# A change to a kernel

A Trainium2 kernel in Tile for eight cores. Each change is traced through the code before it is run; then its result is given, and at the end why.

## The inputs

From the reference program:

~~~python
kernel_name = 'mk_conv_seq_d1_conv_nhwc512_r4_debddf'
~~~

The reference program's inputs, by name, type and shape, before any split over the cores:

~~~text
x: bfloat16 [32, 56, 56, 128]
L0_conv_norm1_g: bfloat16 [128]
L0_conv_norm1_b: bfloat16 [128]
L0_conv_qkv_w: bfloat16 [384, 128]
L0_conv_qkv_b: bfloat16 [384]
L0_conv_rel_pos_table: bfloat16 [169, 16]
L0_conv_proj_w: bfloat16 [128, 128]
L0_conv_proj_b: bfloat16 [128]
L0_conv_norm2_g: bfloat16 [128]
L0_conv_norm2_b: bfloat16 [128]
L0_conv_fc1_w: bfloat16 [512, 128]
L0_conv_fc1_b: bfloat16 [512]
L0_conv_fc2_w: bfloat16 [128, 512]
L0_conv_fc2_b: bfloat16 [128]
~~~

## The kernel

This version passes the check below.

~~~python
import numpy as np
import ml_dtypes
import concourse.bass as bass
from concourse import mybir
from concourse.replica_groups import PhysicalAddress
from concourse.libnrt import get_dma_mask_from_physical, logical_to_physical_core_id
BF = mybir.dt.bfloat16
F32 = mybir.dt.float32
AF = mybir.ActivationFunctionType
OP = mybir.AluOpType
ET = mybir.EngineType
PSUM = bass.MemoryType.PSUM
DRAM = bass.MemoryType.DRAM
SCALE = 8 ** -0.5
EPS = 1e-5
SHIFT = 40.0
ZLO = 2.0 ** -86
ZHI = 2.0 ** 38
ZLN = 24
NSTRIP = 16
NX = 13
def input_shard_spec():
    return {}
def _consts():
    f = {}
    ident = np.eye(128)
    f["ident"] = ident
    pq = np.zeros((128, 112))
    for img in range(2):
        for r in range(7):
            for w in range(8):
                pq[64 * img + r * 8 + w, 56 * img + w * 7 + r] = 1
    f["permt"] = pq
    po = np.zeros((128, 98))
    for c in range(2):
        for k in range(49):
            po[64 * c + k, k * 2 + c] = 1
    f["permo"] = po
    db = np.zeros((128, 2, 128))
    bc = np.zeros((128, 64))
    pk = np.zeros((128, 128))
    for g in range(2):
        bc[64 * g + 53, :49] = 1
        for k in range(49):
            j, r = k // 7, k % 7
            db[(6 - j) * 7 + (6 - r), g, 64 * g + k] = 1
            bc[64 * g + k, k] = 1
            bc[64 * g + 49 + (2 if r >= 4 else 0) + (1 if j >= 4 else 0), k] = 1
        for h in range(8):
            for d in range(8):
                pk[(g * 8 + h) * 8 + d, g * 64 + d * 8 + h] = 1
    f["dsel"] = db.reshape(128, 256)
    f["bc"] = bc
    f["permqk"] = pk
    mk = np.zeros((4, 4, 8, 49))
    for i in range(4):
        for k in range(49):
            j, r = k // 7, k % 7
            dj = (j >= 4) != bool(i & 1)
            dr = (r >= 4) != bool(i & 2)
            mk[i, 1, :, k] = -100 if dj else 0
            mk[i, 2, :, k] = -100 if dr else 0
            mk[i, 3, :, k] = -100 if dj or dr else 0
    mk = np.concatenate([mk.reshape(4, 4 * 392), np.full((1, 4 * 392), -SHIFT)], 0)
    order = ["ident", "permt", "permo", "dsel", "bc", "permqk"]
    offs, o = {}, 0
    for n in order:
        offs[n] = (o, f[n].shape[1])
        o += f[n].shape[1]
    big = np.concatenate([f[n] for n in order], 1)
    b = ml_dtypes.bfloat16
    return big.astype(b), offs, np.ascontiguousarray(mk).astype(b)
def kernel(tc, ins, outs):
    nc = tc.nc
    out = outs[0]
    x = ins["x"]
    P = {k[3:]: v for k, v in ins.items() if k.startswith("L0_")}
    P = {k.replace("conv_", ""): v for k, v in P.items()}
    big_np, offs, mk_np = _consts()
    big_d = nc.inline_tensor(big_np, name="kbig")
    mk_d = nc.inline_tensor(mk_np, name="kmk")
    with (
        tc.tile_pool(name="cst", bufs=1) as cst,
        tc.tile_pool(name="wk", bufs=2) as wk,
        tc.tile_pool(name="grp", bufs=5) as grp,
        tc.tile_pool(name="sps", bufs=2, space=PSUM) as sps,
        tc.tile_pool(name="mps", bufs=2, space=PSUM) as mps,
        tc.tile_pool(name="dr", bufs=1, space=DRAM) as dr,
    ):
        nc.scalar.preload_act_table_set("natural_log_exp_and_others")
        def mm_tile():
            return mps.tile([128, 1024], F32, name="mm")
        def s_tile():
            return sps.tile([128, 2, 512], F32, name="S")
        C = cst.tile([128, big_np.shape[1]], BF, name="C")
        nc.scalar.dma_start(out=C[:], in_=big_d[:, :])
        def cc(n):
            o, w = offs[n]
            return C[:, o:o + w]
        ident, permt, permo, dsel, bc, permqk = [cc(n) for n in ["ident", "permt", "permo", "dsel", "bc", "permqk"]]
        X = [cst.tile([128, 7, 128], BF, name=f"X{i}") for i in range(NX)]
        pid = nc.sync.partition_id()
        xflat = x.rearrange("n h w c -> n (h w c)")
        def load(s, parts=(0, 1)):
            ip, wh = s // 8, s % 8
            fl = X[s % NX][:].rearrange("p j c -> p (j c)")
            for part in parts:
                for i in range(2):
                    sel = bass.ds(pid * 4 + (ip * 2 + i), 1)
                    segs = [(64 * i, 7, 7 * wh + 3, False)] if wh < 7 else [(64 * i, 4, 52, True), (64 * i + 32, 3, 0, False)]
                    for pp, n, row0, last in segs:
                        base = row0 * 7168 + 384
                        k = n * 8 - 1 if last else n * 8 + 8
                        if part == 0:
                            nc.sync.dma_start(
                                out=fl[pp:pp + k, :],
                                in_=xflat[sel, base:base + k * 896].rearrange("o (p f) -> (o p) f", f=896))
                            if last:
                                nc.sync.dma_start(
                                    out=fl[pp + k:pp + k + 1, 0:512],
                                    in_=xflat[sel, base + k * 896:base + k * 896 + 512])
                        else:
                            nc.sync.dma_start(out=fl[pp + 7:pp + n * 8:8, 512:896],
                                              in_=x[sel, row0:row0 + n, 0:3, :].rearrange("o r w c -> (o r) (w c)"))
        load(0, (0,))
        load(1, (0,))
        load(0, (1,))
        load(1, (1,))
        HT = [cst.tile([128, 4, 7, 128], BF, name=f"HT{i}") for i in range(2)]
        raw = HT[0][:].rearrange("p a b c -> p (a b c)")
        Wqkv = raw[:, 0:384].rearrange("p (a c) -> p a c", c=128)
        nc.scalar.dma_start(out=Wqkv, in_=P["qkv_w"].rearrange("(a p) c -> p a c", p=128))
        Wpn = raw[:, 384:512]
        nc.scalar.dma_start(out=Wpn, in_=P["proj_w"][:, :])
        W1n = raw[:, 512:1024].rearrange("p (a c) -> p a c", c=128)
        nc.scalar.dma_start(out=W1n, in_=P["fc1_w"].rearrange("(a p) c -> p a c", p=128))
        W2n = raw[:, 1024:1536]
        nc.scalar.dma_start(out=W2n, in_=P["fc2_w"][:, :])
        VR = cst.tile([32, 128], BF, name="VR")
        nc.vector.memset(VR[:], 0.0)
        r0 = 0
        vrow = {}
        for n in ["norm1_g", "norm1_b", "qkv_b", "proj_b", "norm2_g", "norm2_b", "fc1_b", "fc2_b"]:
            k = P[n].shape[0] // 128
            nc.gpsimd.dma_start(out=VR[r0:r0 + k, :], in_=P[n].rearrange("(a c) -> a c", c=128))
            vrow[n] = r0
            r0 += k
        TB = raw[0:49, 1536:2320].rearrange("p (a b c) -> p a b c", a=7, b=7)
        tab = P["rel_pos_table"]
        for jj in range(7):
            src = bass.AP(tab, jj * 16, [[13 * 16, 7], [13 * 16, 7], [1, 112]])
            nc.gpsimd.dma_start(out=TB[jj * 7:(jj + 1) * 7].rearrange("p a b c -> p a (b c)"), in_=src)
        KT = [cst.tile([128, 800], BF, name=f"KT{i}") for i in range(3)]
        QT = [cst.tile([128, 2, 8, 392], BF, name=f"QT{i}") for i in range(3)]
        for i in range(3):
            nc.gpsimd.memset(KT[i][:, 784:800], 0.0)
        for i in range(3):
            (nc.gpsimd if i else nc.vector).memset(QT[i][:].rearrange("p i h n -> p (i h n)").bitcast(F32), 0.0)
        BQ = cst.tile([128, 4, 392], BF, name="BQ")
        Vc = cst.tile([128, 32], F32, name="Vc")
        Vb = cst.tile([128, 32], BF, name="Vb")
        p = mm_tile()
        nc.tensor.matmul(p[:, 0:32], VR[:], ident[0:32, 0:32], start=True, stop=True)
        nc.vector.tensor_copy(Vc[:], p[:, 0:32])
        nc.vector.tensor_copy(Vb[:], Vc[:])
        def col(n, i=0):
            return Vc[:, vrow[n] + i:vrow[n] + i + 1]
        def colb(n, i=0):
            return Vb[:, vrow[n] + i:vrow[n] + i + 1]
        epsc = cst.tile([128, 1], F32, name="epsc")
        nc.vector.memset(epsc[:], EPS)
        ZA = cst.tile([128, 2 * NSTRIP, 2, 16, 2], F32, name="ZA")
        FR = cst.tile([128, 8, 2], F32, name="FR")
        FL = cst.tile([128, 2], F32, name="FL")
        FB = cst.tile([128, 2], F32, name="FB")
        FC = cst.tile([128, 1], F32, name="FC")
        FD = cst.tile([1, 1], mybir.dt.int32, name="FD")
        onec = cst.tile([128, 2], F32, name="onec")
        for t in (FR, FL, onec):
            nc.vector.memset(t[:], 1.0)
        mhalf = cst.tile([128, 7], F32, name="mhalf")
        nc.vector.memset(mhalf[:], -0.5)
        zsh = cst.tile([128, 1], F32, name="zsh")
        nc.vector.memset(zsh[:], ZLN * float(np.log(2.0)))
        ones = cst.tile([1, 128], BF, name="ones")
        nc.vector.memset(ones[:], 1.0)
        WT = cst.tile([128, 3, 128], BF, name="WT")
        p = mm_tile()
        for a in range(3):
            nc.tensor.matmul(p[:, a * 128:(a + 1) * 128], Wqkv[:, a, :], permqk if a < 2 else ident, start=True, stop=True)
        nc.vector.tensor_copy(WT[:], p[:, 0:384].rearrange("p (a c) -> p a c", c=128))
        WQ = cst.tile([128, 128], BF, name="WQ")
        WK = cst.tile([128, 128], BF, name="WK")
        WV = cst.tile([128, 128], BF, name="WV")
        nc.vector.tensor_scalar(WQ[:], WT[:, 0, :], col("norm1_g"), SCALE, OP.mult, OP.mult)
        nc.vector.tensor_scalar(WK[:], WT[:, 1, :], col("norm1_g"), None, OP.mult)
        nc.vector.tensor_scalar(WV[:], WT[:, 2, :], col("norm1_g"), None, OP.mult)
        bq = cst.tile([128, 1], F32, name="bq")
        bv = cst.tile([128, 1], BF, name="bv")
        p = mm_tile()
        nc.tensor.matmul(p[:, 0:1], WT[:, 0, :], colb("norm1_b"), start=True, stop=False)
        nc.tensor.matmul(p[:, 0:1], permqk, colb("qkv_b", 0), start=False, stop=True)
        nc.tensor.matmul(p[:, 1:2], WT[:, 2, :], colb("norm1_b"), start=True, stop=True)
        nc.vector.tensor_scalar(bq[:], p[:, 0:1], SCALE, None, OP.mult)
        nc.vector.tensor_scalar(bv[:], p[:, 1:2], col("qkv_b", 2), None, OP.add)
        WPT = cst.tile([128, 128], BF, name="WPT")
        p = mm_tile()
        nc.tensor.matmul(p[:, 0:128], Wpn, ident, start=True, stop=True)
        nc.vector.tensor_copy(WPT[:], p[:, 0:128])
        pb = cst.tile([128, 128], BF, name="pb")
        b2 = cst.tile([128, 128], BF, name="b2")
        rows2 = cst.tile([1, 2, 128], BF, name="rows2")
        nc.scalar.dma_start(out=rows2[:, 0, :], in_=P["proj_b"].rearrange("(a c) -> a c", c=128))
        nc.scalar.dma_start(out=rows2[:, 1, :], in_=P["fc2_b"].rearrange("(a c) -> a c", c=128))
        bvr = cst.tile([128, 128], BF, name="bvr")
        nc.vector.tensor_scalar(bvr[:], ident, 0.0, bv[:, 0:1], OP.mult, OP.add)
        p = mm_tile()
        nc.tensor.matmul(p[:, 0:128], bvr[:], WPT[:], start=True, stop=False)
        nc.tensor.matmul(p[:, 0:128], ones[:], rows2[:, 0, :], start=False, stop=True)
        nc.tensor.matmul(p[:, 512:640], ones[:], rows2[:, 1, :], start=True, stop=True)
        nc.vector.tensor_copy(pb[:], p[:, 0:128])
        nc.vector.tensor_copy(b2[:], p[:, 512:640])
        W1T = cst.tile([128, 4, 128], BF, name="W1T")
        W1R = cst.tile([128, 4, 128], BF, name="W1R")
        p = mm_tile()
        for a in range(4):
            nc.tensor.matmul(p[:, a * 128:(a + 1) * 128], W1n[:, a, :], ident, start=True, stop=True)
        nc.vector.tensor_copy(W1R[:], p[:, 0:512].rearrange("p (a c) -> p a c", c=128))
        nc.vector.tensor_scalar(W1T[:], W1R[:], col("norm2_g"), None, OP.mult)
        b1 = cst.tile([128, 4], F32, name="b1")
        p = mm_tile()
        for a in range(4):
            nc.tensor.matmul(p[:, a:a + 1], W1R[:, a, :], colb("norm2_b"), start=True, stop=True)
        nc.vector.tensor_tensor(b1[:], p[:, 0:4], Vc[:, vrow["fc1_b"]:vrow["fc1_b"] + 4], OP.add)
        W2T = cst.tile([128, 4, 128], BF, name="W2T")
        p = mm_tile()
        for a in range(4):
            nc.tensor.matmul(p[:, a * 128:(a + 1) * 128], W2n[:, a * 128:(a + 1) * 128], ident, start=True, stop=True)
        nc.scalar.activation(W2T[:], p[:, 0:512].rearrange("p (a c) -> p a c", c=128), AF.Copy)
        p = mm_tile()
        for g in range(2):
            nc.tensor.matmul(p[:, 0:392], dsel[0:49, g * 128:(g + 1) * 128],
                             TB[:, :, :, g * 8:g * 8 + 8].rearrange("k r j f -> k f j r"), start=(g == 0), stop=(g == 1))
        nc.vector.tensor_copy(BQ[:], p[:, 0:392].unsqueeze(1).to_broadcast([128, 4, 392]))
        for g in range(2):
            nc.sync.dma_start(out=BQ[64 * g + 49:64 * g + 54].rearrange("p t n -> p (t n)"), in_=mk_d[:, :])
        VA = [cst.tile([128, 8, 16, 18], BF, name=f"VA{i}") for i in range(4)]
        for i, t in enumerate(VA):
            (nc.vector if i < 2 else nc.gpsimd).memset(t[:].rearrange("p a b c -> p (a b c)").bitcast(F32), 0.0)
            nc.gpsimd.memset(t[0:49, :, :, 16:17], 1.0)
            nc.gpsimd.memset(t[64:113, :, :, 17:18], 1.0)
        PT = [cst.tile([128, 8 * 784 + 16], BF, name=f"PT{i}") for i in range(2)]
        for t in PT:
            nc.gpsimd.memset(t[:, 8 * 784:], 1.0)
        OT = [[cst.tile([128, 400], BF, name=f"OT{i}_{g}") for g in range(2)] for i in range(2)]
        for t in OT:
            for u in t:
                nc.gpsimd.memset(u[:, 392:], 0.0)
        for t in HT:
            nc.gpsimd.memset(t[:, :, :, 56:64], 0.0)
        land = dr.tile([8, 2, 2, 8, 56, 896], BF, name="land", addr_space="Local")
        res = dr.tile([2, 2, 8, 56, 896], BF, name="res", addr_space="Local")
        def ln_stats(src, st):
            for j in range(7):
                nc.vector.bn_stats(st[0:120, j, :], src[0:120, j, :])
        def ln_small(st, n, tag):
            d = wk.tile([128, 4, n], F32, name="sd" + tag)
            me, mo, ve, vo = st[0:120, :, 1], st[0:120, :, 4], st[0:120, :, 2], st[0:120, :, 5]
            d0, d1, d2, d3 = [d[0:120, i, :] for i in range(4)]
            nc.vector.tensor_tensor(d0, me, mo, OP.subtract)
            nc.vector.tensor_tensor(d1, ve, vo, OP.add)
            nc.vector.tensor_tensor(d2, me, mo, OP.add)
            nc.vector.scalar_tensor_tensor(d0, d0, 32.0, d0, OP.mult, OP.mult)
            nc.vector.tensor_tensor(d1, d1, d0, OP.add)
            return d
        def ln_rstd(d):
            d0, d1, d2, d3 = [d[0:120, i, :] for i in range(4)]
            nc.scalar.activation(d1, d1, AF.Ln, bias=epsc[0:120], scale=1.0 / 128)
            nc.scalar.activation(d1, d1, AF.Exp, scale=-0.5)
            nc.vector.scalar_tensor_tensor(d3, d2, -0.5, d1, OP.mult, OP.mult)
        def ln_norm(src, dst, d, o, eng=None):
            for j in range(7):
                (eng or nc.gpsimd).tensor_scalar(dst[0:120, j, :], src[0:120, j, :], d[0:120, 1, o + j:o + j + 1],
                                        d[0:120, 3, o + j:o + j + 1], OP.mult, OP.add)
        ln1 = {}
        def ln1_batch(strips):
            n = len(strips)
            st = wk.tile([128, 7 * n, 6], F32, name=f"sta{n}")
            for i, s in enumerate(strips):
                ln_stats(X[s % NX], st[:, 7 * i:7 * i + 7, :])
            d = ln_small(st, 7 * n, f"a{n}")
            for i, s in enumerate(strips):
                ln1[s] = (d, 7 * i)
            return d
        yT_, y_, x1_, xb_, z_, O_, d2_, y2_, y2T_ = {}, {}, {}, {}, {}, {}, {}, {}, {}
        late, hold = [], [False]
        def defer(f):
            if hold[0]:
                late.append(f)
            else:
                f()
        def flush():
            while late:
                late.pop(0)()
        def a_norm(s):
            y = wk.tile([128, 7, 128], BF, name="y")
            d, o = ln1.pop(s)
            ln_norm(X[s % NX], y, d, o, nc.vector if s < 2 else None)
            y_[s] = y
        def a_tr(s):
            y = y_.pop(s)
            p = mm_tile()
            for j in range(7):
                nc.tensor.matmul(p[:, j * 128:j * 128 + 112], y[0:120, j, :], permt[0:120, :], start=True, stop=True)
            yT = wk.tile([128, 16, 49], BF, name="yT")
            nc.vector.tensor_copy(yT[:].rearrange("p v (j r) -> p j v r", r=7),
                                  p[:, 0:896].rearrange("p (j t) -> p j t", t=128)[:, :, 0:112].rearrange("p j (v r) -> p j v r", r=7))
            yT_[s] = yT
        def a_q(s):
            yT = yT_[s]
            p = mm_tile()
            for i in range(2):
                nc.tensor.matmul(p[:, i * 512:i * 512 + 392], WQ[:], yT[:, 8 * i:8 * i + 8, :], start=True, stop=True)
            Qd = wk.tile([128, 2, 392], BF, name="Qd")
            nc.vector.tensor_scalar(Qd[:], p[:].rearrange("p (i n) -> p i n", n=512)[:, :, 0:392], bq[:, 0:1], None, OP.add)
            for h in range(8):
                eng = nc.scalar if s == 0 and h % 2 else nc.sync
                eng.dma_start(out=QT[s % 3][h::8, :, h, :], in_=Qd[h::8])
        def a_k(s):
            yT = yT_[s]
            KTt = KT[s % 3]
            p = mm_tile()
            for i in range(2):
                nc.tensor.matmul(p[:, i * 512:i * 512 + 392], WK[:], yT[:, 8 * i:8 * i + 8, :], start=True, stop=True)
            pv = p[:].rearrange("p (i n) -> p i n", n=512)[:, :, 0:392]
            defer(lambda: nc.scalar.activation(KTt[:, 0:784].rearrange("p (i n) -> p i n", i=2), pv, AF.Copy))
        def a_v(s):
            yT = yT_.pop(s)
            VAt = VA[s % 4]
            p = mm_tile()
            for w in range(8):
                for i in range(2):
                    nc.tensor.matmul(p[64 * i:64 * i + 49, w * 128:(w + 1) * 128], yT[:, 8 * i + w, :], WV[:], start=True, stop=True)
            for i in range(2):
                dst = VAt[64 * i:64 * i + 49].rearrange("p w f e -> p (w f) e")[:, :, 8 * i:8 * i + 8]
                src = p[64 * i:64 * i + 49, :].rearrange("p (b d) -> p b d", d=8)
                if i == 0:
                    e0 = nc.vector.tensor_copy(dst, src)
                else:
                    def fin(dst=dst, src=src, e0=e0):
                        e1 = nc.scalar.activation(dst, src, AF.Copy)
                        tc.declare_no_dep(e1.ins, e0.ins, reason="disjoint partitions")
                    defer(fin)
        S_ = {}
        def b_s(s, w):
            St = s_tile()
            ty = (2 if s % 8 == 7 else 0) + (1 if w == 7 else 0)
            for g in range(2):
                for i in range(2):
                    nc.tensor.matmul(St[64 * i:64 * i + 64, g, 0:392],
                                     KT[s % 3][64 * g:64 * g + 64, i * 392 + w * 49:i * 392 + w * 49 + 64],
                                     QT[s % 3][64 * g:64 * g + 64, i, :, w * 49:w * 49 + 49], start=True, stop=False)
            for g in range(2):
                for i in range(2):
                    nc.tensor.matmul(St[64 * i:64 * i + 64, g, 0:392], bc[64 * g:64 * g + 64, :],
                                     BQ[64 * g:64 * g + 64, ty], start=False, stop=True)
            S_[s, w] = St
        def b_exp(s, w):
            St = S_.pop((s, w))
            nc.scalar.activation(PT[s % 2][0:113, w * 784:(w + 1) * 784].rearrange("p (g n) -> p g n", g=2),
                                 St[0:113, :, 0:392], AF.Exp)
        def c_pv(s, t):
            p = mm_tile()
            for a2 in range(2):
                for f in range(16):
                    for c in range(2):
                        w = 4 * t + 2 * a2 + c
                        nc.tensor.matmul(p[64 * c:64 * c + 64, a2 * 512 + f * 18:a2 * 512 + f * 18 + 18],
                                         PT[s % 2][0:113, w * 784 + f * 49:w * 784 + f * 49 + 64],
                                         VA[s % 4][0:113, w, f, :], start=True, stop=True)
            z_[s, t] = p
        zl_ = {}
        def c_clamp(s, t):
            p = z_[s, t]
            pv = p[0:113].rearrange("p (a n) -> p a n", a=2)[:, :, 0:288].rearrange("p a (f e) -> p a f e", e=18)
            nc.vector.tensor_scalar(ZA[0:113, 2 * s + t], pv[:, :, :, 16:18], ZHI, ZLO, OP.min, OP.max)
        def c_ln(s, t):
            zl = wk.tile([128, 2, 16, 2], F32, name="zl")
            zc = ZA[:, 2 * s + t]
            nc.scalar.activation(zl[0:113], zc[0:113], AF.Ln, scale=2.0 ** ZLN)
            zl_[s, t] = zl
        def c_z(s, t):
            p = z_.pop((s, t))
            zl = zl_.pop((s, t))
            pv = p[0:113].rearrange("p (a n) -> p a n", a=2)[:, :, 0:288].rearrange("p a (f e) -> p a f e", e=18)
            zi = wk.tile([128, 2, 16, 2], F32, name="zi")
            nc.scalar.activation(zi[0:113], zl[0:113], AF.Exp, scale=-1.0, bias=zsh[0:113, 0:1])
            if t == 0:
                O_[s] = wk.tile([128, 2, 2, 2, 16, 8], BF, name="Oq")
            O = O_[s]
            for a2 in range(2):
                nc.vector.tensor_tensor(O[0:113, t, a2].rearrange("p i f d -> p f i d"),
                                        pv[:, a2, :, 0:16].rearrange("p f (i d) -> p f i d", i=2),
                                        zi[0:113, a2].unsqueeze(3).to_broadcast([113, 16, 2, 8]), OP.mult)
        def c_tr(s):
            O = O_.pop(s)
            p = mm_tile()
            for i in range(2):
                for a in range(4):
                    nc.tensor.matmul(p[:, i * 512 + a * 128:i * 512 + a * 128 + 98],
                                     O[0:113, a // 2, a % 2, i].rearrange("p f d -> p (f d)"), permo[0:113, :], start=True, stop=True)
            Ot = OT[s % 2]
            for i in range(2):
                dst = Ot[i][:, 0:392].rearrange("p (n a c) -> p a n c", a=4, c=2)
                src = p[:, i * 512:(i + 1) * 512].rearrange("p (a n) -> p a n", a=4)[:, :, 0:98].rearrange("p a (n c) -> p a n c", c=2)
                if i == 0:
                    e0 = nc.vector.tensor_copy(dst, src)
                else:
                    def fin(dst=dst, src=src, e0=e0):
                        e1 = nc.scalar.activation(dst, src, AF.Copy)
                        tc.declare_no_dep(e1.ins, e0.ins, reason="disjoint")
                    defer(fin)
        def c_xb(s):
            xb = X[s % NX]
            nc.gpsimd.tensor_tensor(xb[0:120], X[s % NX][0:120], pb[0:120].unsqueeze(1).to_broadcast([120, 7, 128]), OP.add)
            xb_[s] = xb
        def c_proj(s):
            Ot = OT[s % 2]
            pj = mm_tile()
            for j in range(7):
                for i in range(2):
                    nc.tensor.matmul(pj[64 * i:64 * i + 64, j * 128:(j + 1) * 128],
                                     Ot[i][:, j * 56:j * 56 + 64], WPT[:], start=True, stop=True)
            x1 = X[s % NX]
            nc.vector.tensor_tensor(x1[0:120], pj[0:120, 0:896].rearrange("p (j c) -> p j c", c=128), xb_.pop(s)[0:120], OP.add)
            x1_[s] = x1
        def d_stats(s):
            st = wk.tile([128, 7, 6], F32, name="stb")
            ln_stats(x1_[s], st)
            d2_[s] = ln_small(st, 7, "b")
        def d_norm(s, nopwl=False):
            d = d2_.pop(s)
            if nopwl:
                d0, d1, d2, d3 = [d[0:120, i, :] for i in range(4)]
                nc.vector.tensor_scalar(d1, d1, 1.0 / 128, EPS, OP.mult, OP.add)
                nc.gpsimd.tensor_tensor(d1, d1, mhalf[0:120], OP.pow)
                nc.vector.scalar_tensor_tensor(d3, d2, -0.5, d1, OP.mult, OP.mult)
            else:
                ln_rstd(d)
            y2 = wk.tile([128, 7, 128], BF, name="y2")
            ln_norm(x1_[s], y2, d, 0)
            x1 = x1_[s]
            nc.gpsimd.tensor_tensor(x1[0:120], x1[0:120], b2[0:120].unsqueeze(1).to_broadcast([120, 7, 128]), OP.add)
            y2_[s] = y2
        def d_tr(s):
            y2 = y2_.pop(s)
            p = mm_tile()
            for j in range(7):
                nc.tensor.matmul(p[:, j * 128:j * 128 + 120], y2[0:120, j, :], ident[0:120, 0:120], start=True, stop=True)
            yT = grp.tile([128, 7, 120], BF, name="y2T")
            nc.vector.tensor_copy(yT[:], p[:, 0:896].rearrange("p (j t) -> p j t", t=128)[:, :, 0:120])
            y2T_[s] = yT
        def e_fc1(s, b):
            yT = y2T_[s]
            ht = HT[s % 2]
            p = mm_tile()
            for i in range(2):
                nc.tensor.matmul(p[:, i * 512:i * 512 + 392], W1T[:, b, :], yT[:, :, 64 * i:64 * i + 56], start=True, stop=True)
            nc.scalar.activation(ht[:, b].rearrange("p j (i t) -> p i j t", i=2)[:, :, :, 0:56],
                                 p[:].rearrange("p (i n) -> p i n", i=2)[:, :, 0:392].rearrange("p i (j t) -> p i j t", t=56),
                                 AF.Gelu, bias=b1[:, b:b + 1])
        f2_ = {}
        def e_fc2(s, js, store=True):
            if js[0] == 0:
                y2T_.pop(s)
                f2_[s] = s_tile().rearrange("p a b -> p (a b)")
            ht = HT[s % 2]
            x1 = X[s % NX]
            p = f2_[s]
            for j in js:
                for b in range(4):
                    nc.tensor.matmul(p[0:120, j * 128:(j + 1) * 128], ht[:, b, j, 0:120], W2T[:, b, :],
                                     start=(b == 0), stop=(b == 3))
            if js[-1] == 6:
                x1_.pop(s)
                nc.vector.tensor_tensor(x1[0:120], p[0:120, 0:896].rearrange("p (j c) -> p j c", c=128), x1[0:120], OP.add)
                for i in range(2 if store else 0):
                    nc.sync.dma_start(out=res[s // 8, i, s % 8], in_=x1[64 * i:64 * i + 56].rearrange("p j c -> p (j c)"))
        N = NSTRIP
        ephase = {3: range(0, 2), 6: range(2, 5), 9: range(5, 8), 12: range(8, 11), 14: range(11, 13), 15: range(13, 16)}
        nextln = {3: range(7, 10), 6: range(10, 13), 9: range(13, 16)}
        sched = {(4, 5): (0, None, []), (5, 5): (None, 0, [0]), (6, 5): (None, None, [1]),
                 (7, 5): (1, None, []), (8, 5): (None, 1, [2]), (9, 5): (None, None, [3]),
                 (10, 5): (2, None, [4]), (11, 5): (None, 2, [5]), (12, 5): (None, None, [6]),
                 (13, 5): (3, None, [7]), (14, 5): (None, 3, [8]), (15, 2): (None, None, [9]), (15, 5): (4, None, [10])}
        def body(tcc):
            for s in (0, 1):
                ln_rstd(ln1_batch([s]))
                a_norm(s)
            for s in (0, 1):
                a_tr(s)
                a_q(s)
                a_k(s)
                a_v(s)
                if s == 0:
                    for q in (0, 1):
                        for t in (2, 3, 4):
                            load(t, (q,))
            load(5, (0,))
            load(6, (0,))
            load(5, (1,))
            ln_rstd(ln1_batch([2, 3, 4]))
            a_norm(2)
            pend_rstd = None
            gi = 0
            for s in range(N):
                if s == 1:
                    ln_rstd(ln1_batch([5, 6]))
                if pend_rstd is not None:
                    ln_rstd(pend_rstd)
                    pend_rstd = None
                if s == 0:
                    b_s(0, 0)
                pre, A = s - 1 >= 0, s + 2 < N
                if pre:
                    c_xb(s - 1)
                if s + 7 < N:
                    load(s + 7, (0,))
                if s + 6 < N:
                    load(s + 6, (1,))
                for w in range(8):
                    if (s, w) in sched:
                        sg, rg, strips = sched[s, w]
                        if sg is not None:
                            relay(nc.sync, groups[sg], True)
                        exchange(tcc, sg, rg, strips)
                    if w < 7:
                        b_s(s, w + 1)
                    elif s + 1 < N:
                        b_s(s + 1, 0)
                    if pre and w in (2, 3):
                        c_ln(s - 1, w - 2)
                    b_exp(s, w)
                    flush()
                    hold[0] = w < 7
                    if pre and w in (0, 1):
                        c_pv(s - 1, w)
                        c_clamp(s - 1, w)
                    if pre and w in (2, 3):
                        c_z(s - 1, w - 2)
                    if w == 2 and A:
                        a_tr(s + 2)
                    if w == 3:
                        if A:
                            a_q(s + 2)
                        if s - 2 >= 0:
                            d_norm(s - 2)
                    if w == 4 and s + 3 < N:
                        a_norm(s + 3)
                    if w == 4 and A:
                        a_k(s + 2)
                    if w == 5 and pre:
                        c_tr(s - 1)
                    if w == 6 and A:
                        a_v(s + 2)
                    if w == 7:
                        if pre:
                            c_proj(s - 1)
                            d_stats(s - 1)
                        if s - 2 >= 0:
                            d_tr(s - 2)
                hold[0] = False
                flush()
                if s == N - 1:
                    c_xb(s)
                    c_pv(s, 0)
                    c_clamp(s, 0)
                    c_ln(s, 0)
                    c_pv(s, 1)
                    c_clamp(s, 1)
                    c_z(s, 0)
                    c_ln(s, 1)
                    c_z(s, 1)
                    d_norm(s - 1)
                    nc.vector.tensor_reduce(FL[0:113, 0:1], ZA[0:113].rearrange("p s a f i -> p (s a f i)"), mybir.AxisListType.X, OP.max)
                    nc.vector.tensor_reduce(FL[0:113, 1:2], ZA[0:113].rearrange("p s a f i -> p (s a f i)"), mybir.AxisListType.X, OP.min)
                if s in ephase:
                    nc.scalar.preload_act_table_set("gelu_and_others")
                    last = None
                    if s in nextln:
                        pend_rstd = ln1_batch(list(nextln[s]))
                    for e in ephase[s]:
                        if e == 13:
                            c_tr(15)
                            exchange(tcc, None, 4, [11])
                        if e == 14:
                            d_tr(14)
                        if e == 15:
                            d_tr(15)
                        for b in range(4):
                            e_fc1(e, b)
                            if b >= 1 and last is not None:
                                e_fc2(last, [range(0, 3), range(3, 5), range(5, 7)][b - 1])
                            if e == 13 and b == 1:
                                c_proj(15)
                                d_stats(15)
                                d_norm(15, True)
                                exchange(tcc, None, None, [12])
                        if e == 15:
                            exchange(tcc, 5, None, [], flags="send")
                        last = e
                    e_fc2(last, range(7))
                    if s != N - 1:
                        nc.scalar.preload_act_table_set("natural_log_exp_and_others")
            exchange(tcc, 6, 5, [13], flags="recv")
            for g in (5, 6, 7):
                relay(nc.sync, groups[g], True)
            nc.vector.tensor_reduce(FB[:, 0:1], FR[:, :, 0], mybir.AxisListType.X, OP.max)
            nc.vector.tensor_reduce(FB[:, 1:2], FR[:, :, 1], mybir.AxisListType.X, OP.min)
            nc.vector.tensor_scalar(FB[:, 0:1], FB[:, 0:1], ZHI, None, OP.is_lt)
            nc.vector.tensor_scalar(FB[:, 1:2], FB[:, 1:2], ZLO, None, OP.is_gt)
            nc.vector.tensor_tensor(FC[:], FB[:, 0:1], FB[:, 1:2], OP.mult)
            p = mm_tile()
            nc.tensor.matmul(p[0:1, 0:1], FC[:], onec[:, 0:1], start=True, stop=True)
            nc.vector.tensor_scalar(FD[:], p[0:1, 0:1], 128.0, None, OP.is_lt)
            exchange(tcc, 7, 6, [14])
            exchange(tcc, None, 7, [15])
        groups = [[0, 1], [2, 3, 4], [5, 6, 7], [8, 9, 10], [11, 12], [13], [14], [15]]
        def ranges(strips):
            rr = []
            for t in strips:
                q, h = t // 8, t % 8
                if rr and rr[-1][0] == q and rr[-1][2] == h:
                    rr[-1][2] = h + 1
                else:
                    rr.append([q, h, h + 1])
            return rr
        Ov = out.rearrange("(k q i) h w c -> k q i h (w c)", q=2, i=2)
        Lv = land[:].rearrange("k q i h (r w) f -> k q i (h r) (w f)", w=8)
        Rv = res[:].rearrange("q i h (r w) f -> q i (h r) (w f)", w=8)
        def relay(eng, strips, own):
            for q, h0, h1 in ranges(strips):
                segs = [(h0 * 7, min(h1 * 7, 53))]
                if h1 == 8:
                    segs.append((53, 56))
                for a0, a1 in segs:
                    o0 = (a0 + 3) % 56
                    n = a1 - a0
                    for i in range(2):
                        if own:
                            eng.dma_start(out=Ov[0, q, i, o0:o0 + n, 384:7168], in_=Rv[q, i, a0:a1, 0:6784])
                            eng.dma_start(out=Ov[0, q, i, o0:o0 + n, 0:384], in_=Rv[q, i, a0:a1, 6784:7168])
                        else:
                            eng.dma_start(out=Ov[1:8, q, i, o0:o0 + n, 384:7168], in_=Lv[1:8, q, i, a0:a1, 0:6784])
                            eng.dma_start(out=Ov[1:8, q, i, o0:o0 + n, 0:384], in_=Lv[1:8, q, i, a0:a1, 6784:7168])
        def exchange(tcc, sg, rg, strips, flags=None):
            for arm in tc.SwitchCoreId([ET.Pool], n=128):
                rank = arm.logical % 8
                node = arm.node_id_4
                if rank == 0:
                    if sg == 0:
                        tcc.wait_entry_barrier(synchronizes=[land[:]])
                    if flags == "recv":
                        total = 0
                        for r in range(1, 8):
                            src = logical_to_physical_core_id(arm.logical + r, node, trn_type="TRN2")
                            total += bin(get_dma_mask_from_physical(src, arm.pa.phys)).count("1")
                        tcc.wait_inc(tcc.sems[len(groups)], total, acquire=[FR[:]])
                        nc.gpsimd.tensor_copy(FR[:, 0, :], FL[:])
                    if rg is not None:
                        total = 0
                        for r in range(1, 8):
                            src = logical_to_physical_core_id(arm.logical + r, node, trn_type="TRN2")
                            total += bin(get_dma_mask_from_physical(src, arm.pa.phys)).count("1") * len(ranges(groups[rg]))
                        tcc.wait_inc(tcc.sems[rg], total, acquire=[land[1:8, q, :, h0:h1] for q, h0, h1 in ranges(groups[rg])])
                    relay(nc.gpsimd, strips, False)
                elif sg is not None:
                    dst = logical_to_physical_core_id(arm.logical - rank, node, trn_type="TRN2")
                    pa = PhysicalAddress.from_phys(dst, node_id=node)
                    if flags == "send":
                        tcc.remote_dma(FR[:, rank, :], FL[:], remote_sem=tcc.sems[len(groups)], pid=pa.pnc, routing_id=pa.rid,
                                       dma_engine_mask=get_dma_mask_from_physical(arm.pa.phys, dst))
                    for q, h0, h1 in ranges(groups[sg]):
                        pat = "i h p f -> i (h p f)"
                        tcc.remote_dma(land[rank, q, :, h0:h1].rearrange(pat).rearrange("i (a b) -> i a b", a=64),
                                       res[q, :, h0:h1].rearrange(pat).rearrange("i (a b) -> i a b", a=64),
                                       remote_sem=tcc.sems[sg], pid=pa.pnc, routing_id=pa.rid,
                                       dma_engine_mask=get_dma_mask_from_physical(arm.pa.phys, dst))
        with tc.collective(replica_groups=[list(range(8))], shared_outs=[land[:], FR[:]], sems=len(groups) + 1) as tcc:
            with tc.manual_schedule(engines={ET.Activation, ET.Pool}):
                body(tcc)
        bad = nc.values_load(FD[0:1, 0:1], min_val=0, max_val=1)
        xr = dr.tile([33, 56, 56, 128], BF, name="xr", addr_space="Local")
        yr = dr.tile([32, 56, 56, 128], BF, name="yr", addr_space="Local")
        xrf = xr[:].rearrange("n h w c -> n (h w c)").rearrange("n f -> (n f)")
        yrf = yr[:].rearrange("n h w c -> n (h w c)").rearrange("n f -> (n f)")
        IM = 401408
        cuts = [(0, 3, 53), (53, 0, 3)]
        def slow(pr, wh, bottom):
            Xt = X[0]
            for i in range(2):
                nc.sync.dma_start(
                    out=Xt[64 * i:64 * i + 64].rearrange("p j c -> p (j c)"),
                    in_=xrf[bass.ds(pr * (2 * IM) + wh * 50176 + i * IM, 64 * 896)].rearrange("(p f) -> p f", f=896))
            ln_rstd(ln1_batch([0]))
            a_norm(0)
            a_tr(0)
            a_q(0)
            a_k(0)
            yT = yT_.pop(0)
            V2 = wk.tile([128, 2, 8, 128], BF, name="V2")
            for i in range(2):
                p = mm_tile()
                for w in range(8):
                    nc.tensor.matmul(p[0:49, w * 128:(w + 1) * 128], yT[:, 8 * i + w, :], WV[:], start=True, stop=True)
                nc.vector.tensor_copy(V2[0:49, i], p[0:49, :].rearrange("p (w c) -> p w c", c=128))
            O = wk.tile([128, 2, 2, 2, 16, 8], BF, name="Oq")
            nc.vector.memset(O[:].rearrange("p t a i f d -> p (t a i f d)"), 0.0)
            for w in range(8):
                ty = (2 if bottom else 0) + (1 if w == 7 else 0)
                c = w % 2
                P2 = wk.tile([128, 2, 16, 49], BF, name="P2")
                for i in range(2):
                    St = s_tile()
                    for g in range(2):
                        for h in range(8):
                            o = St[0:49, g, h * 49:h * 49 + 49]
                            nc.tensor.matmul(o, QT[0][64 * g:64 * g + 64, i, h, w * 49:w * 49 + 49],
                                             KT[0][64 * g:64 * g + 64, i * 392 + w * 49:i * 392 + w * 49 + 49], start=True, stop=False)
                            nc.tensor.matmul(o, BQ[64 * g:64 * g + 64, ty, h * 49:h * 49 + 49],
                                             bc[64 * g:64 * g + 64, 0:49], start=False, stop=True)
                    sv = St[0:49, :, 0:392].rearrange("p g (h k) -> p g h k", k=49)
                    E = wk.tile([128, 2, 8, 49], F32, name="E")
                    mz = wk.tile([128, 2, 16], F32, name="mz")
                    m = mz[0:49, 0].rearrange("p (g h) -> p g h", g=2)
                    z = mz[0:49, 1].rearrange("p (g h) -> p g h", g=2)
                    nc.vector.tensor_reduce(m, sv, mybir.AxisListType.X, OP.max)
                    for g in range(2):
                        nc.vector.tensor_tensor(E[0:49, g], sv[:, g], m[:, g].unsqueeze(2).to_broadcast([49, 8, 49]), OP.subtract)
                    nc.scalar.activation(E[0:49], E[0:49], AF.Exp)
                    nc.vector.tensor_reduce(z, E[0:49], mybir.AxisListType.X, OP.add)
                    nc.vector.reciprocal(z, z)
                    PB = wk.tile([128, 16, 49], BF, name="PB")
                    nc.vector.tensor_tensor(PB[0:49], E[0:49].rearrange("p g h k -> p (g h) k"),
                                            mz[0:49, 1].unsqueeze(2).to_broadcast([49, 16, 49]), OP.mult)
                    p = mm_tile()
                    for f in range(16):
                        o = (f // 8) * 512 + (f % 8) * 49
                        nc.tensor.matmul(p[0:49, o:o + 49], PB[0:49, f, :], ident[0:49, 0:49], start=True, stop=True)
                    nc.vector.tensor_copy(P2[0:49, i].rearrange("p (g f) q -> p g (f q)", g=2),
                                          p[0:49, :].rearrange("p (g n) -> p g n", g=2)[:, :, 0:392])
                p = mm_tile()
                for i in range(2):
                    for f in range(16):
                        nc.tensor.matmul(p[64 * c:64 * c + 49, i * 128 + f * 8:i * 128 + f * 8 + 8],
                                         P2[0:49, i, f, :], V2[0:49, i, w, f * 8:f * 8 + 8], start=True, stop=True)
                nc.vector.tensor_copy(O[64 * c:64 * c + 49, w // 4, (w // 2) % 2].rearrange("p i f d -> p (i f d)"),
                                      p[64 * c:64 * c + 49, 0:256])
            O_[0] = O
            c_tr(0)
            c_xb(0)
            c_proj(0)
            d_stats(0)
            d_norm(0)
            d_tr(0)
            for b in range(4):
                e_fc1(0, b)
            e_fc2(0, range(7), store=False)
            for i in range(2):
                nc.sync.dma_start(
                    out=yrf[bass.ds(pr * (2 * IM) + wh * 50176 + i * IM, 56 * 896)].rearrange("(p f) -> p f", f=896),
                    in_=Xt[64 * i:64 * i + 56].rearrange("p j c -> p (j c)"))
        with tc.If(bad > 0):
            nc.sync.dma_start(out=xr[32, 0:8], in_=x[0, 0:8])
            for ua, ub, un in cuts:
                for va, vb, vn in cuts:
                    nc.sync.dma_start(out=xr[0:32, ua:ua + un, va:va + vn, :].rearrange("n h w c -> n h (w c)"),
                                      in_=x[:, ub:ub + un, vb:vb + vn, :].rearrange("n h w c -> n h (w c)"))
            with tc.For_i(0, 16) as pr:
                with tc.For_i(0, 7) as wh:
                    slow(pr, wh, False)
                slow(pr, 7, True)
            for ua, ub, un in cuts:
                for va, vb, vn in cuts:
                    nc.sync.dma_start(out=out[:, ub:ub + un, vb:vb + vn, :].rearrange("n h w c -> n h (w c)"),
                                      in_=yr[:, ua:ua + un, va:va + vn, :].rearrange("n h w c -> n h (w c)"))
~~~

## The check

Each version is built for the chip and then run in the instruction-level simulator with its race detector on. The run must end, and the outputs must be finite and agree with the reference within bounds. A version can fail by a data race, a semaphore race, a deadlock, NaN or inf, wrong values, a read of memory that it has not written, or a refusal by the build. The simulator fills memory that was never written with NaN and refuses most reads of bytes that still belong to an earlier tile. Tile gives a tile its slot at its first write; tiles of one tag take their slots in the order in which the code first writes them, while other ready work may be reordered; a deadlock over slots is found when the kernel is built. The race detector takes semaphore waits and drains, with what follows from them, as order. Queue order serves between TensorE's matmuls and transposes, except in the row-tile case below; on another engine it does not order a compute instruction's write after an earlier compute instruction's read, whatever the distance. It also counts as data races, when nothing orders them, two engines on one PSUM bank and 32-partition quadrant, reads included; two matmuls from different row tiles of one tiling mode into one bank and quadrant; and two Pool instructions in which different Q7 cores both read or both write the same 16 partitions, the cores being counted from each operand's start partition. A wait on an engine's compute instruction covers its earlier compute instructions. Most reads of SBUF or PSUM bytes last written under another tensor's name are refused, padding included.

## Change 1, to the kernel above

~~~diff
--- before.py
+++ after.py
@@ -258,8 +258,8 @@
                 nc.gpsimd.memset(u[:, 392:], 0.0)
         for t in HT:
             nc.gpsimd.memset(t[:, :, :, 56:64], 0.0)
-        land = dr.tile([8, 2, 2, 8, 56, 896], BF, name="land", addr_space="Local")
-        res = dr.tile([2, 2, 8, 56, 896], BF, name="res", addr_space="Local")
+        land = dr.tile([8, 2, 2, 8, 7, 7552], BF, name="land", addr_space="Local")
+        res = dr.tile([2, 2, 8, 7, 7552], BF, name="res", addr_space="Local")
         def ln_stats(src, st):
             for j in range(7):
                 nc.vector.bn_stats(st[0:120, j, :], src[0:120, j, :])
@@ -485,32 +485,32 @@
                 x1_.pop(s)
                 nc.vector.tensor_tensor(x1[0:120], p[0:120, 0:896].rearrange("p (j c) -> p j c", c=128), x1[0:120], OP.add)
                 for i in range(2 if store else 0):
-                    nc.sync.dma_start(out=res[s // 8, i, s % 8], in_=x1[64 * i:64 * i + 56].rearrange("p j c -> p (j c)"))
+                    dst = res[s // 8, i, s % 8]
+                    nc.sync.dma_start(out=dst[:, 384:7552].rearrange("r (w f) -> r w f", f=896),
+                                      in_=x1[64 * i:64 * i + 56].rearrange("(r w) j c -> r w (j c)", w=8))
+                    nc.sync.dma_start(out=dst[:, 0:384],
+                                      in_=x1[64 * i + 7:64 * i + 56:8, 4:7].rearrange("p j c -> p (j c)"))
         N = NSTRIP
-        ephase = {3: range(0, 2), 6: range(2, 5), 9: range(5, 8), 12: range(8, 11), 14: range(11, 13), 15: range(13, 16)}
-        nextln = {3: range(7, 10), 6: range(10, 13), 9: range(13, 16)}
-        sched = {(4, 5): (0, None, []), (5, 5): (None, 0, [0]), (6, 5): (None, None, [1]),
-                 (7, 5): (1, None, []), (8, 5): (None, 1, [2]), (9, 5): (None, None, [3]),
-                 (10, 5): (2, None, [4]), (11, 5): (None, 2, [5]), (12, 5): (None, None, [6]),
-                 (13, 5): (3, None, [7]), (14, 5): (None, 3, [8]), (15, 2): (None, None, [9]), (15, 5): (4, None, [10])}
+        ephase = {3: [0, 1], 5: [2, 3], 7: [4, 5], 9: [6, 7], 11: [8, 9], 13: [10, 11], 14: [12], 15: [13, 14, 15]}
+        nextln = {3: [7, 8], 5: [9, 10], 7: [11, 12], 9: [13, 14], 11: [15]}
+        sched = {(4, 5): (0, None, []), (5, 5): (None, 0, [0]), (6, 5): (1, None, [1]), (7, 5): (None, 1, [2]),
+                 (8, 5): (2, None, [3]), (9, 5): (None, 2, [4]), (10, 5): (3, None, [5]), (11, 5): (None, 3, [6]),
+                 (12, 5): (4, None, [7]), (13, 5): (None, 4, [8]), (14, 5): (5, None, [9]),
+                 (15, 2): (6, 5, [10]), (15, 5): (None, None, [11])}
         def body(tcc):
             for s in (0, 1):
                 ln_rstd(ln1_batch([s]))
                 a_norm(s)
-            for s in (0, 1):
-                a_tr(s)
-                a_q(s)
-                a_k(s)
-                a_v(s)
-                if s == 0:
-                    for q in (0, 1):
-                        for t in (2, 3, 4):
-                            load(t, (q,))
+            a_tr(0)
+            a_q(0)
+            a_k(0)
+            for q in (0, 1):
+                for t in (2, 3, 4):
+                    load(t, (q,))
             load(5, (0,))
             load(6, (0,))
             load(5, (1,))
-            ln_rstd(ln1_batch([2, 3, 4]))
-            a_norm(2)
+            a_v(0)
             pend_rstd = None
             gi = 0
             for s in range(N):
@@ -538,8 +538,6 @@
                         b_s(s, w + 1)
                     elif s + 1 < N:
                         b_s(s + 1, 0)
-                    if pre and w in (2, 3):
-                        c_ln(s - 1, w - 2)
                     b_exp(s, w)
                     flush()
                     hold[0] = w < 7
@@ -547,21 +545,42 @@
                         c_pv(s - 1, w)
                         c_clamp(s - 1, w)
                     if pre and w in (2, 3):
+                        c_ln(s - 1, w - 2)
                         c_z(s - 1, w - 2)
-                    if w == 2 and A:
+                    if s == 0:
+                        if w == 0:
+                            a_tr(1)
+                            d234 = ln1_batch([2, 3, 4])
+                        if w == 1:
+                            a_q(1)
+                            ln_rstd(d234)
+                            a_norm(2)
+                        if w == 2:
+                            a_k(1)
+                        if w == 3:
+                            a_v(1)
+                        if w == 4:
+                            a_tr(2)
+                        if w == 5:
+                            a_q(2)
+                        if w == 6:
+                            a_k(2)
+                        if w == 7:
+                            a_v(2)
+                    if w == 2 and A and s:
                         a_tr(s + 2)
                     if w == 3:
-                        if A:
+                        if A and s:
                             a_q(s + 2)
                         if s - 2 >= 0:
                             d_norm(s - 2)
                     if w == 4 and s + 3 < N:
                         a_norm(s + 3)
-                    if w == 4 and A:
+                    if w == 4 and A and s:
                         a_k(s + 2)
                     if w == 5 and pre:
                         c_tr(s - 1)
-                    if w == 6 and A:
+                    if w == 6 and A and s:
                         a_v(s + 2)
                     if w == 7:
                         if pre:
@@ -592,7 +611,6 @@
                     for e in ephase[s]:
                         if e == 13:
                             c_tr(15)
-                            exchange(tcc, None, 4, [11])
                         if e == 14:
                             d_tr(14)
                         if e == 15:
@@ -605,15 +623,15 @@
                                 c_proj(15)
                                 d_stats(15)
                                 d_norm(15, True)
-                                exchange(tcc, None, None, [12])
+                                exchange(tcc, None, 6, [12])
                         if e == 15:
-                            exchange(tcc, 5, None, [], flags="send")
+                            exchange(tcc, 7, None, [], flags="send")
                         last = e
                     e_fc2(last, range(7))
                     if s != N - 1:
                         nc.scalar.preload_act_table_set("natural_log_exp_and_others")
-            exchange(tcc, 6, 5, [13], flags="recv")
-            for g in (5, 6, 7):
+            exchange(tcc, 8, 7, [13], flags="recv")
+            for g in (7, 8, 9):
                 relay(nc.sync, groups[g], True)
             nc.vector.tensor_reduce(FB[:, 0:1], FR[:, :, 0], mybir.AxisListType.X, OP.max)
             nc.vector.tensor_reduce(FB[:, 1:2], FR[:, :, 1], mybir.AxisListType.X, OP.min)
@@ -623,9 +641,9 @@
             p = mm_tile()
             nc.tensor.matmul(p[0:1, 0:1], FC[:], onec[:, 0:1], start=True, stop=True)
             nc.vector.tensor_scalar(FD[:], p[0:1, 0:1], 128.0, None, OP.is_lt)
-            exchange(tcc, 7, 6, [14])
-            exchange(tcc, None, 7, [15])
-        groups = [[0, 1], [2, 3, 4], [5, 6, 7], [8, 9, 10], [11, 12], [13], [14], [15]]
+            exchange(tcc, 9, 8, [14])
+            exchange(tcc, None, 9, [15])
+        groups = [[0, 1], [2, 3], [4, 5], [6, 7], [8, 9], [10, 11], [12], [13], [14], [15]]
         def ranges(strips):
             rr = []
             for t in strips:
@@ -636,8 +654,8 @@
                     rr.append([q, h, h + 1])
             return rr
         Ov = out.rearrange("(k q i) h w c -> k q i h (w c)", q=2, i=2)
-        Lv = land[:].rearrange("k q i h (r w) f -> k q i (h r) (w f)", w=8)
-        Rv = res[:].rearrange("q i h (r w) f -> q i (h r) (w f)", w=8)
+        Lv = land[:].rearrange("k q i h r f -> k q i (h r) f")
+        Rv = res[:].rearrange("q i h r f -> q i (h r) f")
         def relay(eng, strips, own):
             for q, h0, h1 in ranges(strips):
                 segs = [(h0 * 7, min(h1 * 7, 53))]
@@ -646,13 +664,11 @@
                 for a0, a1 in segs:
                     o0 = (a0 + 3) % 56
                     n = a1 - a0
-                    for i in range(2):
-                        if own:
-                            eng.dma_start(out=Ov[0, q, i, o0:o0 + n, 384:7168], in_=Rv[q, i, a0:a1, 0:6784])
-                            eng.dma_start(out=Ov[0, q, i, o0:o0 + n, 0:384], in_=Rv[q, i, a0:a1, 6784:7168])
-                        else:
-                            eng.dma_start(out=Ov[1:8, q, i, o0:o0 + n, 384:7168], in_=Lv[1:8, q, i, a0:a1, 0:6784])
-                            eng.dma_start(out=Ov[1:8, q, i, o0:o0 + n, 0:384], in_=Lv[1:8, q, i, a0:a1, 6784:7168])
+                    if own:
+                        eng.dma_start(out=Ov[0, q, :, o0:o0 + n, :], in_=Rv[q, :, a0:a1, 0:7168])
+                    else:
+                        for i in range(2):
+                            eng.dma_start(out=Ov[1:8, q, i, o0:o0 + n, :], in_=Lv[1:8, q, i, a0:a1, 0:7168])
         def exchange(tcc, sg, rg, strips, flags=None):
             for arm in tc.SwitchCoreId([ET.Pool], n=128):
                 rank = arm.logical % 8
@@ -681,7 +697,7 @@
                         tcc.remote_dma(FR[:, rank, :], FL[:], remote_sem=tcc.sems[len(groups)], pid=pa.pnc, routing_id=pa.rid,
                                        dma_engine_mask=get_dma_mask_from_physical(arm.pa.phys, dst))
                     for q, h0, h1 in ranges(groups[sg]):
-                        pat = "i h p f -> i (h p f)"
+                        pat = "i h r f -> i (h r f)"
                         tcc.remote_dma(land[rank, q, :, h0:h1].rearrange(pat).rearrange("i (a b) -> i a b", a=64),
                                        res[q, :, h0:h1].rearrange(pat).rearrange("i (a b) -> i a b", a=64),
                                        remote_sem=tcc.sems[sg], pid=pa.pnc, routing_id=pa.rid,
~~~

### Trace

1. The diff in order.
   - `land` and `res` rows become [.., 7, 7552] in DRAM.
   - `e_fc2` stores each image half with two sync DMAs instead of one.
   - `ephase`, `nextln` and `sched` are retimed.
   - The prologue keeps only strip 0's `a_tr`, `a_q`, `a_k`, `a_v`. Strip 1's, `a_norm(2)` and the statistics of 2 to 4 move into s=0, where strip 2's are retimed (tags `y`, `yT`, `Qd`, `mm`, `sta3`).
   - `c_ln` moves behind `b_exp` and `flush`.
   - Exchange indices change: ten groups, eleven semaphores.
   - `Lv`, `Rv`, `relay` and the remote pattern follow the new rows.

2. Row layout. 7552 = 384 + 7168. The first store fills 384:7552 with eight windows of 896. The second fills 0:384 from partitions 64i+7, +15, ..., +55, columns j=4..6, which are seven rows of 384 elements. The old code sent R[6784:7168] to output columns 0:384, and 6784 = 7*896 + 512, so it is window 7, j=4. The old code sent R[0:6784] to 384:7168. Reading 0:7168 of the new row gives both. Every byte of a row is written by the two stores, so the whole-row remote copy reads nothing unwritten.

3. Is the source `x1[64 * i:64 * i + 56].rearrange("(r w) j c -> r w (j c)", w=8)` addressable? The Trainium skill's DMA page warns that an SBUF-side pattern whose later dim steps whole partitions builds, runs and mis-addresses. Here r steps 8 partitions 7 times and w steps 1 partition 8 times. Since 8 = 8*1, the two dims fold into one walk of 56 consecutive partitions, unlike the page's `(k p) f -> p k f`, whose order cannot fold. The named elements are partitions 64i to 64i+55 in order, each once, all inside `X`. Unfolded, the queue would take w as an element step and run from X into the neighbouring tensor. The printed lines do not show the lowering, so this stays the main open risk.

4. The second source, `x1[64 * i + 7:64 * i + 56:8, 4:7]`, steps partitions in dim 0 only, with 384 contiguous elements. That is legal under the same page. Both stores read X after the final add, and their writes to `res` are disjoint.

5. Does the remote copy divide? One strip is 7*7552 = 52864 elements, and 52864/64 = 826. Two strips give 1652. Each group lies in a single q: [6,7] is h 6:8 of q=0, and [8,9] is h 0:2 of q=1. `ranges` therefore gives one range per group, and sender count and receiver total both count one DMA.

6. Are strips stored before they are sent? `ephase` finishes 0,1 at s=3 and group 0 goes at (4,5). 2,3 finish at s=5, sent at (6,5). 4,5 at s=7, sent at (8,5). 6,7 at 9, sent at (10,5). 8,9 at 11, sent at (12,5). 10,11 at 13, sent at (14,5). 12 at 14, sent at (15,2). In the last phase 13's `e_fc2` completes during e=14, and group 7 goes after e=15's fc1 calls. Groups 8 and 9 go at the end. Each send is issued after its stores in the code, and Tile tracks `res`.

7. Are landed strips waited for? Waits 0 to 4 come at s=5,7,9,11,13. Wait 5 comes at (15,2), wait 6 with relay [12], wait 7 with [13], wait 8 with [14], wait 9 with [15]. Relays cover 0 to 15 once each, none before its group's wait. `FR` uses `tcc.sems[10]` of `len(groups) + 1` = 11. Ranks other than 0 have no `wait_inc` in these arms, so no cycle appears among these waits.

8. Can the moved prologue starve a two-slot tag? `y`: strips 0 and 1 occupy both slots. `a_tr(0)` precedes the loop, `a_tr(1)` is at w=0, and `a_norm(2)` is at w=1. `a_tr(2)` precedes `a_norm(3)` at w=4. `yT`: strip 0 is released by `a_v(0)`, 1 is made at w=0 and released at w=3, 2 is made at w=4 and released at w=7.

9. Deferred copies and `mm`. `a_k(1)` at w=2 is deferred and flushed at w=3 before `a_v(1)`. That one's ACT half is flushed at w=4 before `a_tr(2)`. `a_k(2)` at w=6 is flushed at w=7, where `a_v(2)` runs with hold false. `b_s(1,0)` is issued at w=7, after KT and QT of strip 1 are written. No user precedes its writer.

10. Layer-norm supply. Batches [7,8], [9,10], [11,12], [13,14], [15] are taken at s=3,5,7,9,11. Part 1 of strip s+6 is issued at s, so strips up to 9, 11, 13, 15 and 15 have been loaded. `a_norm(s+3)` first needs 7 at s=4, 9 at 6, 11 at 8, 13 at 10 and 15 at 12, each after `pend_rstd` runs. Tag `sda2` reused at s=5 needs [5,6] done, and `a_norm(6)` is at s=3.

11. X reuse: `load(13)` at s=6 overwrites X[0], finished at s=3. `load(14)` at s=7 follows strip 1 at s=3. `load(15)` at s=8 follows strip 2 at s=5. `d_tr` leads each `ephase` entry, with at most two `y2T` waiting of five.

12. `c_ln` behind `b_exp`: clamp t=0 is at w=0 and `c_ln` at w=2, immediately before its `c_z`. The two `mm` slots held by `c_pv` are freed at w=2 and w=3 as needed by `a_tr` and `a_q`. ACT still has the logarithm-exponential set at that point, since the gelu phases come after w=7.

13. Weighing. Schedule, counts, slots and coverage all agree. The riskiest new access is the split-partition source of step 3. The line `"(r w) j c -> r w (j c)"` names consecutive partitions that fold into one walk, which favours correct data. If it is not folded, the first failure would be a read of a neighbouring tensor's bytes. The forecast is a pass, with that reservation.

Verdict before the run: it passes the check (chance of passing: 60 in 100).

### Result

The version read memory that it had not written, or went out of bounds.

~~~text
concourse.bass_interp.WorkerFailure: Worker process crashed during simulation: 1 (exit code 1), 2 (exit code 1), 3 (exit code 1), 4 (exit code 1), 5 (exit code 1), 6 (exit code 1), 7 (exit code 1), 8 (exit code 1)
Worker 1 raised ValueError: X0_114: access pattern [[7168, 7], [1, 7168]] at element offset 0, with 2-byte elements, spans bytes [0, 14336) of each partition, counted from the tensor's first byte there, but the tensor's bytes there are [0, 1792). On trn2 a run past the end does not wrap into the next partition: it lands on whatever is allocated after the tensor in the same one. Keep the access inside the tensor, or allocate one tensor that covers the whole range
(The other workers' errors are in this exception's `raised`, and on stderr.)
~~~

## Trying a fix

The message names X0_114 and the pattern [[7168, 7], [1, 7168]]. It comes from the source of the first store in `e_fc2`, `.rearrange("(r w) j c -> r w (j c)", w=8)`. One partition of `X` has 7*128 = 896 elements, 1792 bytes. Dim 0 steps 8*896 = 7168, and w (step 896, count 8) merges with the 896 contiguous elements into [1, 7168], which is 14336 bytes in one partition. Step 3 named this danger but trusted r and w to fold; instead w folded into the element dim. A repair must keep partitions in dim 0 alone while the 7552-wide DRAM rows stay. Seven stores of eight consecutive partitions do that, one per row. The second store already steps partitions only in dim 0, and no other printed SBUF source has this split.

~~~diff
--- before.py
+++ after.py
@@ -487,6 +487,7 @@
                 for i in range(2 if store else 0):
                     dst = res[s // 8, i, s % 8]
-                    nc.sync.dma_start(out=dst[:, 384:7552].rearrange("r (w f) -> r w f", f=896),
-                                      in_=x1[64 * i:64 * i + 56].rearrange("(r w) j c -> r w (j c)", w=8))
+                    for r in range(7):
+                        nc.sync.dma_start(out=dst[r, 384:7552].rearrange("(w f) -> w f", f=896),
+                                          in_=x1[64 * i + 8 * r:64 * i + 8 * r + 8].rearrange("p j c -> p (j c)"))
                     nc.sync.dma_start(out=dst[:, 0:384],
                                       in_=x1[64 * i + 7:64 * i + 56:8, 4:7].rearrange("p j c -> p (j c)"))
~~~

Each source is now eight partitions of 896 elements, inside the tensor, and each target is 8*896 = 7168 elements of row r. With the second store every byte of the 7552 is still written once. The new risk is the count: sixteen stores per strip instead of four, all of which sends and own relays must wait for. The crash came before the retimed prologue and exchanges could be fully tested, so a hidden second fault remains possible. Chance of passing: 80 in 100.

The patched version passed the check.

The run confirms the row-wise stores and, with them, the rest of the change as one version; it does not prove the retimed prologue, the schedule or the new relays one by one, and the patched version was not run on a chip. The patch cures the fault and adds no order of its own. It gives up the single bulk store per image half. Stores per window, stepping eight partitions in dim 0, would also do.

## Why change 1 failed

The rule is stated by the Trainium skill's SBUF and DMA pages: partitions come from dim 0 alone, and a run past the row's end stays in the same partition. Left unfolded, w would still be a whole-partition step in a later dim and break it.

Before the change, the store used `"p j c -> p (j c)"`, with 56 partitions in dim 0 and one tensor row as the run. The rows of `res` had the same shape, so no split was needed. The fault is real on a chip: the DMA page measured such reads fetching whatever is allocated next, so `res` would hold wrong data.

The trace in hindsight. Step 3 found the line and the rule, then closed the wrong way. From "Since 8 = 8*1, the two dims fold into one walk of 56 consecutive partitions" it assumed that this fold would be the one applied. Two sums were missing. On the source, w's step equals the length of the element run, so w can merge inward instead. On the destination, the row pitch of 7552 differs from 8 x 896 = 7168, so r and w cannot merge there. All these numbers are printed.

Its phrase "all inside `X`" is true of the flat view only; by partition, the run leaves the tensor. Step 2 relied on that store to fill every row.

Step 13 named the right failure and still forecast a pass. Step 4's source is sound by the same rule, and the patched version keeps it.

To carry over. When a DMA splits the partition dim of its SBUF side, write both sides as step and count: a partition step outside dim 0, or a run past the end of the tensor's row, breaks the SBUF addressing rule even if the flat view looks contiguous. Only a destination walked through a shape register may step partitions in a later dim.
